# A change to a kernel

A Trainium2 kernel in raw Bass. Each change is traced through the code before it is run; then its result is given, and at the end why.

## The inputs

From the reference program:

~~~python
kernel_name = 'mk_lm_tower_d1_tok_ids256_r4_2d59cb'
~~~

The reference program's inputs, by name, type and shape:

~~~text
x: int32 [8, 1024]
L0_tok_turns: float32 [50257, 4]
L0_tok_poly_coeffs: float32 [4, 5, 64]
L0_attn_Wq: float32 [64, 512]
L0_attn_bq: float32 [512]
L0_attn_Wk: float32 [64, 512]
L0_attn_bk: float32 [512]
L0_attn_Wv: float32 [64, 512]
L0_attn_bv: float32 [512]
L0_attn_Wo: float32 [512, 64]
L0_attn_bo: float32 [64]
L0_ffn_ln1_w: float32 [64]
L0_ffn_ln2_w: float32 [64]
L0_ffn_wq: float32 [64, 64]
L0_ffn_wk: float32 [32, 64]
L0_ffn_wv: float32 [32, 64]
L0_ffn_wo: float32 [64, 64]
L0_ffn_router_w: float32 [8, 64]
L0_ffn_w1: float32 [8, 170, 64]
L0_ffn_w2: float32 [8, 64, 170]
L0_ffn_w3: float32 [8, 170, 64]
~~~

## The kernel

This version passes the check below. Parts that the changes do not touch are left out, as marked.

~~~python
import math
from contextlib import ExitStack
import concourse.bass as bass
from concourse import mybir
ALU = mybir.AluOpType
ACT = mybir.ActivationFunctionType
AX = mybir.AxisListType.X
F32 = mybir.dt.float32
BF16 = mybir.dt.bfloat16
I32 = mybir.dt.int32
P = 128
B, S, D = 8, 1024, 64
NT = B * S // P
TB = S // P
VOCAB, TURNS, DEGS = 50257, 4, 5
H = 8
NHEADS = B * H
PHI = (1.0 + math.sqrt(5.0)) / 2.0
C1 = PHI * math.sqrt(2.0) * 51.85
C2 = math.pi / PHI
ROUND = 1.5 * 2.0 ** 23
QSCALE = 1618.0 / (8.0 * 3.0)
EXPSCALE = 3.0 / (1618.0 * PHI * PHI)
TURN = C1 / (2.0 * math.pi)
EPS = 1e-5
def wait(eng, s, v):
    if not isinstance(v, int) or v > 0:
        eng.wait_ge(s, v)
def held(eng, s, v):
    if not isinstance(v, int) or v > 0:
        eng.wait_ge(s, v)
        eng.nop(nofuse=True)
def embed(nc, ident, hres, xT_dram, wvo, ids, turns, coeffs, Wv, bv, Wo, bo):
    with ExitStack() as ctx:
        def sb(name, shape, dt=F32):
            return ctx.enter_context(nc.sbuf_tensor(name, shape, dt))
        def sem(name):
            return ctx.enter_context(nc.semaphore(name))
# ... lines 39 to 63 left out
        ps_a = ctx.enter_context(nc.psum_tensor("ps_a", [P, 2, 512], F32))
        ps_e = ctx.enter_context(nc.psum_tensor("ps_e", [P, 2, 512], F32))
        ps_x = ctx.enter_context(nc.psum_tensor("ps_x", [P, 2, 1024], F32))
# ... lines 67 to 93 left out
        def _(pool):
            nc.gpsimd.memset(coef4[:], 0.0).then_inc(zeroed, 1)
            nc.gpsimd.memset(pw[:], 0.0).then_inc(zeroed, 1)
            pool.wait_ge(idx_ok, 1)
            for t in range(NT):
                nc.gpsimd.indirect_dma_start(
                    out=base[:, t, :], out_offset=None, in_=turns[:, :],
                    in_offset=bass.IndirectOffsetOnAxis(ap=idx[:, t:t + 1], axis=0)).then_inc(got, 16)
# ... lines 102 to 128 left out
        def _(dve):
# ... lines 130 to 140 left out
            dve.wait_ge(zeroed, 2)
            pv = pw[:, :, 0:TURNS * DEGS].rearrange("p n (t d) -> p n t d", d=DEGS)
            nc.vector.memset(pv[:, :, :, 0], 1.0).then_inc(pows, 1)
            nc.vector.tensor_tensor(pv[:, :, :, 1], rnd[:], sgn[:], ALU.mult).then_inc(pows, 1)
# ... lines 145 to 210 left out
def lattice(nc, ident, hres, xT_dram, wvo, Wq, bq, Wk, bk):
    RING = 4
    with ExitStack() as ctx:
        def sb(name, shape, dt=F32):
            return ctx.enter_context(nc.sbuf_tensor(name, shape, dt))
        def sem(name):
            return ctx.enter_context(nc.semaphore(name))
# ... lines 218 to 230 left out
        sinb = sb("sinb", [P, RING, S])
        mx = sb("mx", [P, 2, 2 * TB])
        nb = sb("nb", [P, 2, TB])
        ssum = sb("ssum", [P, TB])
        rs = sb("rs", [P, TB])
        negI = sb("negI", [P, P], BF16)
        halfpi = sb("halfpi", [P, 1])
        banks = ctx.enter_context(nc.psum_tensor("banks", [P, 7, 512], F32))
        outp = ctx.enter_context(nc.psum_tensor("outp", [P, 512], F32))
        names = ("consts loadq loadv projd qk_sb vald v_sb qk mags rounded kept factor filtered bias expd "
                 "recip weights weights2 turned xpose squared gauss agd cosd acd nned sined tmul av evac folded "
                 "outd").split()
        (consts, loadq, loadv, projd, qk_sb, vald, v_sb, qk, mags, rounded, kept, factor, filtered, bias,
         expd, recip, weights, weights2, turned, xpose, squared, gauss, agd, cosd, acd, nned, sined, tmul,
         av, evac, folded, outd) = (sem("l_" + n) for n in names)
        NTILE = 2 * TB
        NX = 2 * TB
        HALF = TB // 2
        STEPS = 44
        SCORE = [0, 1, 6, 8, 10, 13, 15, 18, 19, 21, 26, 28, 29, 33, 35, 38]
        ABS, RND, KEEP, FACT, FILT, BIAS = 1, 1, 2, 3, 4, 6
        EXP = [STEPS + o for o in [4, 5, 7, 8, 9, 13, 15, 16]]
        GAUSS = [STEPS + o for o in [12, 13, 15, 17, 18, 20, 22, 26]]
        SINE = [STEPS + o for o in [28, 30, 32, 35, 36, 39, 41, 43]]
        AV = [STEPS + o for o in [34, 37, 39, 42, 49, 51, 53, 58]]
        OUT = (AV[HALF - 1] + 1, AV[-1] + 1)
        FOLD, ADD = OUT[1] + 1, OUT[1] + 2
        PROJ, VAL, EV = (17, 23), 31 + STEPS, 2
        COS, MUL, RED, SIN, P3 = 1, 1, 3, 3, 4
        NORM, TURNS = 1, 3
        DVE_ROWS = (TB // 2 - 1, TB - 1)
        block = ctx.enter_context(nc.Block())
        def over_heads(eng, iteration):
            iteration(0, 0)
            iteration(1, 1)
            with eng.Fori(1, NHEADS // 2 - 1) as i:
                iteration(2 * i, 0)
                iteration(2 * i + 1, 1)
            for t in range(NHEADS - 2, NHEADS + 2):
                iteration(t, t % 2)
        def stages(t, par, s):
            for stage in (2, 1, 0):
                g = t - stage
                if not isinstance(g, int) or 0 <= g < NHEADS:
                    yield g, (par - stage) % 2, s + STEPS * stage
        def folds(g, p):
            if isinstance(g, int):
                return g // 2
            return (g - p) // 2
        def score_bank(n):
            return banks[:, n % 3]
        def turn_pair(k):
            return banks[:, 3 + k % 2 * 2:5 + k % 2 * 2]
        def pair(t):
            return t.rearrange("p (c n) -> p c n", n=512)
        @block.sync
        def _(sp):
            def tokens(t):
                return xT_dram[:, bass.ds((t // H) * S, S)]
            def load_q(t):
                if isinstance(t, int):
                    wait(sp, projd, 2 * t)
                else:
                    wait(sp, vald, t - 2)
                h = t % H
                sp.dma_start(x[0:D, :], tokens(t)).then_inc(loadq, 16)
                sp.dma_start(wqk[0:D, 0:D], Wq[:, bass.ds(h * D, D)]).then_inc(loadq, 16)
                sp.dma_start(wqk[0:D, D:P], Wk[:, bass.ds(h * D, D)]).then_inc(loadq, 16)
                sp.dma_start(wqk[D:D + 1, 0:D], bq.rearrange("(a n) -> a n", a=1)[:, bass.ds(h * D, D)]).then_inc(loadq, 16)
                sp.dma_start(wqk[D:D + 1, D:P], bk.rearrange("(a n) -> a n", a=1)[:, bass.ds(h * D, D)]).then_inc(loadq, 16)
            def load_v(t):
                if isinstance(t, int) and t + 3 > NHEADS:
                    wait(sp, vald, t)
                else:
                    wait(sp, projd, 2 * (t + 3))
                sp.dma_start(x[0:D, :], tokens(t)).then_inc(loadv, 16)
# ... lines 307 to 316 left out
        def _(pool):
# ... lines 318 to 330 left out
            def iteration(t, par):
                for s in range(STEPS):
                    for g, p, a in stages(t, par, s):
                        if a - P3 in SINE:
                            k = SINE.index(a - P3)
                            wait(pool, sined, TB * g + k + 1)
                            wait(pool, agd, TB * (g + 1))
                            nc.gpsimd.tensor_tensor(sinb[:, k % RING], sinb[:, k % RING], ag[:, k],
                                                    ALU.mult).then_inc(tmul, 1)
                        if a - NORM in EXP and EXP.index(a - NORM) not in DVE_ROWS:
                            j = EXP.index(a - NORM)
                            held(pool, recip, TB * g + j + 1)
                            nc.gpsimd.tensor_scalar(att[:, p, j], att[:, p, j], rs[:, j:j + 1], TURN,
                                                    ALU.mult, ALU.mult).then_inc(weights, 1)
                        if a - FACT in SCORE:
                            n = SCORE.index(a - FACT)
                            held(pool, kept, NTILE * g + n + 1)
                            nc.gpsimd.tensor_scalar(mag[:, n % 4], mag[:, n % 4], 1.0, PHI,
                                                    ALU.mult, ALU.add).then_inc(factor, 1)
                        if a - RND in SCORE:
                            n = SCORE.index(a - RND)
                            held(pool, mags, NTILE * g + n + 1)
                            held(pool, kept, NTILE * g + n - 3)
# ... lines 354 to 357 left out
        def _(act):
            act.wait_ge(consts, 7)
            def projections(g, p, c):
                wait(act, projd, 2 * g + c + 1)
                if c == 0:
                    wait(act, qk, NTILE * (g - 1))
                cols = slice(c * 512, (c + 1) * 512)
                rows = slice(p * D, (p + 1) * D)
                nc.scalar.activation(qT[rows, p, cols], outp[0:D], ACT.Copy, scale=QSCALE).then_inc(qk_sb, 1)
                nc.scalar.activation(kT[rows, p, cols], outp[D:P], ACT.Copy).then_inc(qk_sb, 1)
            projections(0, 0, 0)
            projections(0, 0, 1)
            def iteration(t, par):
                for s in range(STEPS):
                    for c in range(2):
                        if s == PROJ[c] + EV and (not isinstance(t, int) or t + 1 < NHEADS):
                            projections(t + 1, 1 - par, c)
                    for g, p, a in stages(t, par, s):
                        if a == VAL + EV:
                            wait(act, vald, g + 1)
                            wait(act, av, TB * g)
                            nc.scalar.activation(vo[:], outp[:].rearrange("p (t d) -> p t d", d=D),
                                                 ACT.Copy, scale=1.0 / TURN).then_inc(v_sb, 1)
                        if a in EXP:
                            j = EXP.index(a)
                            wait(act, bias, TB * g + j + 1)
                            nc.scalar.activation(att[:, p, j], att[:, p, j], ACT.Exp,
                                                 bias=nb[:, p, j:j + 1], scale=EXPSCALE,
                                                 accum_out=ssum[:, j:j + 1]).then_inc(expd, 1)
                        if a - COS in SINE:
                            k = SINE.index(a - COS)
                            wait(act, xpose, NX * g + TB + k + 1)
                            if k < RING:
                                wait(act, agd, TB * (g + 1) - RING + k + 1)
                            else:
                                wait(act, av, TB * g + k - RING + 1)
                            nc.scalar.activation(pair(work[:, k % RING]), turn_pair(k), ACT.Sin,
                                                 bias=halfpi[:, 0:1], scale=-C2 / TURN).then_inc(cosd, 1)
                        if a - SIN in SINE:
                            k = SINE.index(a - SIN)
                            wait(act, nned, TB * g + k + 1)
                            wait(act, av, TB * g + k - RING + 1)
                            nc.scalar.activation(pair(sinb[:, k % RING]), turn_pair(k), ACT.Sin,
                                                 scale=2.0 * math.pi * (1.0 - 2.0 ** -22)).then_inc(sined, 1)
                    for g, p, a in stages(t, par, s):
                        if a - 1 in GAUSS:
                            d = GAUSS.index(a - 1)
                            wait(act, xpose, NX * g + d + 1)
                            if d < RING:
                                wait(act, av, TB * g - RING + d + 1)
                            else:
                                wait(act, agd, TB * g + d - RING + 1)
                            nc.scalar.activation(pair(work[:, d % RING]), turn_pair(d), ACT.Square,
                                                 scale=1.0 / TURN).then_inc(squared, 1)
                    for g, p, a in stages(t, par, s):
                        if a - ABS in SCORE:
                            n = SCORE.index(a - ABS)
                            wait(act, qk, NTILE * g + n + 1)
                            wait(act, filtered, NTILE * g + n - 3)
                            nc.scalar.activation(mag[:, n % 4], score_bank(n), ACT.Abs).then_inc(mags, 1)
                    for g, p, a in stages(t, par, s):
                        if a - 1 in GAUSS:
                            d = GAUSS.index(a - 1)
                            wait(act, squared, TB * g + d + 1)
                            nc.scalar.activation(work[:, d % RING], work[:, d % RING], ACT.Exp,
                                                 scale=-1.0 / PHI).then_inc(gauss, 1)
            over_heads(act, iteration)
        @block.vector
        def _(dve):
            def iteration(t, par):
                for s in range(STEPS):
                    for g, p, a in stages(t, par, s):
                        if a - MUL in SINE:
                            k = SINE.index(a - MUL)
                            wait(dve, cosd, TB * g + k + 1)
                            nc.vector.tensor_tensor(pair(work[:, k % RING]), turn_pair(k), pair(work[:, k % RING]),
                                                    ALU.mult).then_inc(acd, 1)
                        if a in OUT:
                            half = OUT.index(a)
                            wait(dve, av, TB * g + HALF * (half + 1))
                            if p == 0:
                                nc.vector.tensor_copy(acc[:, half], outp[:]).then_inc(evac, 1)
                            else:
                                nc.vector.tensor_tensor(acc[:, half], outp[:], acc[:, half], ALU.add).then_inc(evac, 1)
                        if a == ADD and p == 1:
                            wait(dve, folded, folds(g, p) + 1)
                            hv = hres[:, bass.ds((g // H) * TB, TB), :]
                            nc.vector.tensor_tensor(hv, outp[:].rearrange("p (t d) -> p t d", d=D), hv,
                                                    ALU.add).then_inc(outd, 1)
                        if a - NORM in EXP:
                            j = EXP.index(a - NORM)
                            wait(dve, expd, TB * g + j + 1)
                            nc.vector.reciprocal(rs[:, j:j + 1], ssum[:, j:j + 1]).then_inc(recip, 1)
                    for g, p, a in stages(t, par, s):
                        if a - 2 in GAUSS:
                            d = GAUSS.index(a - 2)
                            wait(dve, gauss, TB * g + d + 1)
                            wait(dve, tmul, TB * (g - 1) + d + 1)
                            nc.vector.tensor_tensor(pair(ag[:, d]), turn_pair(d), pair(work[:, d % RING]),
                                                    ALU.mult).then_inc(agd, 1)
                        if a - NORM in EXP and EXP.index(a - NORM) in DVE_ROWS:
                            j = EXP.index(a - NORM)
                            wait(dve, recip, TB * g + j + 1)
                            nc.vector.tensor_scalar(att[:, p, j], att[:, p, j], rs[:, j:j + 1], TURN,
                                                    ALU.mult, ALU.mult).then_inc(weights2, 1)
                        if a - TURNS in EXP:
                            j = EXP.index(a - TURNS)
                            if j in DVE_ROWS:
                                wait(dve, weights2, 2 * g + j // 4 + 1)
                            else:
                                wait(dve, weights, (TB - 2) * g + j + 1 - j // 4)
                            wait(dve, nned, TB * g)
                            nc.vector.tensor_scalar(nturn[:, j], att[:, p, j], ROUND, -ROUND,
                                                    ALU.add, ALU.add).then_inc(turned, 1)
                    for g, p, a in stages(t, par, s):
                        if a - KEEP in SCORE:
                            n = SCORE.index(a - KEEP)
                            wait(dve, rounded, NTILE * g + n + 1)
                            nc.vector.scalar_tensor_tensor(mag[:, n % 4], near[:, n % 4], 1.0, mag[:, n % 4],
                                                           ALU.mult, ALU.is_gt).then_inc(kept, 1)
                        if a - FILT in SCORE:
                            n = SCORE.index(a - FILT)
                            u, cols = n // 2, slice(n % 2 * 512, (n % 2 + 1) * 512)
                            wait(dve, factor, NTILE * g + n + 1)
# ... lines 482 to 484 left out
                            nc.vector.tensor_tensor_reduce(
                                att[:, p, u, cols], mag[:, n % 4], score_bank(n), 1.0,
                                mx[:, p, n - 1:n] if n % 2 else -3.0e38, ALU.mult, ALU.max,
                                mx[:, p, n:n + 1]).then_inc(filtered, 1)
                        if a - BIAS in SCORE and SCORE.index(a - BIAS) % 2 == 1:
                            n = SCORE.index(a - BIAS)
                            u = n // 2
                            wait(dve, filtered, NTILE * g + n + 1)
# ... lines 493 to 496 left out
        def _(pe):
            pe.wait_ge(consts, 7)
            def project(g, p, c):
                wait(pe, loadq, 80 * (g + 1))
                if c == 0:
                    wait(pe, evac, 2 * (g - 2))
                    wait(pe, outd, folds(g - 2, p))
                else:
                    wait(pe, qk_sb, 4 * g + 2)
                nc.tensor.matmul(outp[:], wqk[:], x[:, c * 512:(c + 1) * 512], start=True, stop=True).then_inc(projd, 1)
            project(0, 0, 0)
            project(0, 0, 1)
            def fill(g, p, k):
                half = k // HALF
                wait(pe, weights, (TB - 2) * g + (TB // 2 - 1) * (half + 1))
                wait(pe, weights2, 2 * g + half + 1)
                for c in range(2):
                    kt = 2 * k % TB + c
                    for i in range(4):
                        mm = nc.tensor.matmul(turn_pair(k)[:, c, i * P:(i + 1) * P],
                                              att[:, p, 4 * half + i, kt * P:(kt + 1) * P], ident[:],
                                              is_transpose=True, start=(i == 0), stop=(i == 3), skip_group_check=True)
                mm.then_inc(xpose, 1)
            def iteration(t, par):
                for s in range(STEPS):
                    for g, p, a in stages(t, par, s):
                        if a - RED in SINE:
                            k = SINE.index(a - RED)
                            half = k // HALF
                            wait(pe, acd, TB * g + k + 1)
# ... lines 527 to 534 left out
                    for g, p, a in stages(t, par, s):
                        if a in GAUSS:
                            d = GAUSS.index(a)
                            if d < 2:
                                wait(pe, sined, TB * (g - 1) + 7 + d)
                            else:
                                wait(pe, agd, TB * g + d - 1)
                            fill(g, p, d)
                        if a in SINE:
                            k = SINE.index(a)
                            if k < 2:
                                wait(pe, agd, TB * g + 7 + k)
                            else:
                                wait(pe, sined, TB * g + k - 1)
                            fill(g, p, k)
                        if a in SCORE:
                            n = SCORE.index(a)
                            if n < 2:
                                wait(pe, qk_sb, 4 * (g + 1))
# ... lines 554 to 557 left out
                    for g, p, a in stages(t, par, s):
                        if a in AV:
                            k = AV.index(a)
                            half = k // HALF
                            wait(pe, acd, TB * g + k + 1)
# ... lines 563 to 573 left out
                            mm.then_inc(av, 1)
                        if a == FOLD and p == 1:
                            wait(pe, evac, 2 * g + 2)
                            for j in range(TB):
# ... lines 578 to 580 left out
                            mm.then_inc(folded, 1)
                        if a == VAL:
                            wait(pe, loadv, 16 * (g + 1))
                            last = isinstance(g, int) and g + 2 >= NHEADS
# ... lines 585 to 591 left out
                    for c in range(2):
                        if s == PROJ[c] and (not isinstance(t, int) or t + 1 < NHEADS):
                            project(t + 1, 1 - par, c)
            over_heads(pe, iteration)
NH, NKV, HD = 4, 2, 16
NE, HID = 8, 170
NC = -(-NE * HID // P)
PAIRS = [(e, j) for e in range(NE) for j in range(HID * e // P, (HID * (e + 1) - 1) // P + 1)]
LAG = 2
EPS_RMS = 1e-6
def causal(nc, ident, hres, x2, wqk4, wvT, woT, ln1, cosT, sinT):
    with ExitStack() as ctx:
        def sb(name, shape, dt=F32):
            return ctx.enter_context(nc.sbuf_tensor(name, shape, dt))
        UNITS = [(qt, h) for qt in range(TB) for h in range(NH)]
        NU = len(UNITS)
# ... lines 608 to 616 left out
        mask = sb("c_mask", [P, S])
# ... lines 618 to 626 left out
        pr = sb("c_pr", [P, 4, S])
        prT = sb("c_prT", [P, 2 * NH, S])
        nm = sb("c_nm", [P, 2, NU])
# ... lines 630 to 632 left out
        sc = ctx.enter_context(nc.psum_tensor("c_sc", [P, 2, S], F32))
        pt = ctx.enter_context(nc.psum_tensor("c_pt", [P, 3, 512], F32))
        yp = ctx.enter_context(nc.psum_tensor("c_yp", [P, 512], F32))
        names = ("w_in zeroed consts wmul ln sqd rooted scaled xT xT_sb proj cosd sind roped pt_done pt_sb pt_sb2 "
                 "sc_done vd v_sb maxed expd yd yT_sb wd w_sb summed spread recip normed wo_add").split()
        (w_in, zeroed, consts, wmul, ln, sqd, rooted, scaled, xT, xT_sb, proj, cosd, sind, roped, pt_done, pt_sb, pt_sb2,
         sc_done, vd, v_sb, maxed, expd, yd, yT_sb, wd, w_sb, summed, spread, recip, normed,
         wo_add) = (ctx.enter_context(nc.semaphore("c_" + n)) for n in names)
        TURN_AT, APPLY_AT = 3, 5
        OUT_AT, WO_AT, ADD_AT = APPLY_AT, APPLY_AT + 1, APPLY_AT + 2
        TAIL = ADD_AT + 1
        ROPE = {17: "q", 19: 0, 21: 1, 23: 2, 25: 3, 27: "k"}
        PIECES = {9: "x", 13: "p0", 15: "p1", 17: "p2", 19: "p3", 21: "v"}
        SEQUENCE = [x for n in range(NU) for x in [n] + ([PIECES[n]] if n in PIECES else [])]
        SLOT = {kind: i % 2 for i, kind in enumerate(PIECES.values())}
        assert all(SEQUENCE.index(kind) % 2 == s for kind, s in SLOT.items()) and len(SEQUENCE) % 2 == 0
        def score_slot(n):
            return SEQUENCE.index(n) % 2
        def parts(n):
            return UNITS[n][0] // 4 + 1
        TURNS_OF = [(n, g) for n in range(NU) for g in range(parts(n))]
        NR = len(TURNS_OF)
        assert NR % 3 == 0
        def turned(b, n, g=None):
            return NR * b + TURNS_OF.index((n, parts(n) - 1 if g is None else g)) + 1
        def by_act(n, g):
            return TURNS_OF.index((n, g)) % 3 == 2
        def moved(b, n, g):
            k = TURNS_OF.index((n, g)) + 1
            return NR // 3 * 2 * b + k - k // 3, NR // 3 * b + k // 3
        def bank(n, g):
            return pt[:, TURNS_OF.index((n, g)) % 3]
        def at(b, n, lag):
            return (b, n - lag) if n >= lag else (b - 1, n - lag + NU)
        def steps(b):
            return TAIL if isinstance(b, int) and b == B else NU
        def pieces(b):
            return not isinstance(b, int) or b + 1 < B
        def exists(b):
            return not isinstance(b, int) or 0 <= b < B
        def over_batches(eng, body):
            body(0, 0)
            with eng.Fori(1, B // 2) as i:
                body(2 * i - 1, 1)
                body(2 * i, 0)
            body(B - 1, (B - 1) % 2)
            body(B, B % 2)
        block = ctx.enter_context(nc.Block())
        @block.sync
        def _(sp):
            for dst, src in ((wqk[:], wqk4), (wv[:], wvT), (cs[:], cosT), (sn[:], sinT),
                             (lnw[:], ln1.rearrange("(p a) -> p a", a=1))):
                sp.dma_start(dst, src).then_inc(w_in, 16)
            sp.wait_ge(zeroed, 1)
            for h in range(NH):
                sp.dma_start(wo[32 * h:32 * h + HD, :], woT[h * HD:(h + 1) * HD, :]).then_inc(w_in, 16)
            sp.wait_ge(w_in, 144)
        @block.gpsimd
        def _(pool):
            nc.gpsimd.memset(wo[:], 0.0).then_inc(zeroed, 1)
            nc.gpsimd.memset(v[:], 0.0).then_inc(consts, 1)
            nc.gpsimd.memset(mask[:], 0.0).then_inc(consts, 1)
            pool.wait_ge(consts, 2)
            nc.gpsimd.affine_select(out=mask[:, S - P:S], in_=mask[:, S - P:S], compare_op=ALU.is_ge, fill=-1e30,
# ... lines 697 to 703 left out
            def rope(b, par, part):
                if part == "q":
                    held(pool, sind, 2 * b + 1)
                    nc.gpsimd.tensor_tensor(q_r[:], q_r[:], q_s[:], ALU.add).then_inc(summed, 1)
                elif part == "k":
                    held(pool, sind, 2 * b + 2)
                    nc.gpsimd.tensor_tensor(k_r[:, par], k_r[:, par], k_s[:], ALU.add).then_inc(roped, 1)
                else:
                    held(pool, summed, b + 1)
                    nc.gpsimd.tensor_scalar(q_h[:, par, part], q_r[:], own[:, part:part + 1], 1.0,
                                            ALU.mult, ALU.mult).then_inc(spread, 1)
            for part in ROPE.values():
                rope(0, 0, part)
            def body(b, par):
                for n in range(steps(b)):
                    if exists(b):
                        w = (UNITS[n][0] + 1) * P
                        held(pool, recip, NU * b + n + 1)
                        nc.gpsimd.tensor_scalar(pr[:, n % 4, 0:w], pr[:, n % 4, 0:w], rs[:, par, n:n + 1], 1.0,
                                                ALU.mult, ALU.mult).then_inc(normed, 1)
                    if n == ADD_AT and exists(b - 1):
# ... lines 725 to 732 left out
        def _(act):
# ... lines 734 to 741 left out
            def tokens_out(b):
                wait(act, xT, b + 1)
                wait(act, proj, 4 * b)
                wait(act, vd, b)
                nc.scalar.activation(xsT[:], sc[0:D, SLOT["x"]], ACT.Copy).then_inc(xT_sb, 1)
            def values_out(b, par):
                wait(act, vd, b + 1)
                nc.scalar.activation(v[:, par, :, 0:HD],
                                     sc[:, SLOT["v"], 0:TB * NKV * HD].rearrange("p (n d) -> p n d", d=HD),
                                     ACT.Copy).then_inc(v_sb, 1)
            act.wait_ge(consts, 6)
            tokens_out(0)
            values_out(0, 0)
            def body(b, par):
                for n in range(steps(b)):
                    if exists(b):
                        wait(act, maxed, NU * b + n + 1)
                        w = (UNITS[n][0] + 1) * P
                        nc.scalar.activation(pr[:, n % 4, 0:w], pr[:, n % 4, 0:w], ACT.Exp,
                                             bias=nm[:, par, n:n + 1], scale=-1.0,
                                             accum_out=sm[:, par, n:n + 1]).then_inc(expd, 1)
                    tb, tn = at(b, n, TURN_AT)
                    if exists(tb):
                        for g in range(parts(tn)):
                            if by_act(tn, g):
                                wid = min(UNITS[tn][0] + 1 - 4 * g, 4) * P
                                wait(act, pt_done, turned(tb, tn, g))
                                wait(act, yd, TB * tb + tn // NH - 1)
# ... lines 770 to 783 left out
        def _(dve):
# ... lines 785 to 811 left out
            def scale_tokens(b):
                wait(dve, xT, b)
                nc.vector.tensor_tensor(xs[:], x2[:, bass.ds(b * TB, TB), :],
                                        rinv[:, bass.ds(b * TB, TB)].unsqueeze(2).to_broadcast([P, TB, D]),
                                        ALU.mult).then_inc(scaled, 1)
            def table(b, par, i):
                dst, tab, done = ((q_r[:], cs, cosd), (q_s[:], sn, sind), (k_r[:, par], cs, cosd),
                                  (k_s[:], sn, sind))[i]
                wait(dve, proj, 4 * b + i + 1)
                wait(dve, roped, b)
                nc.vector.tensor_tensor(dst, sc[:, SLOT["p%d" % i]], tab[:], ALU.mult).then_inc(done, 1)
            scale_tokens(0)
            for i in range(4):
                table(0, 0, i)
            dve.wait_ge(consts, 6)
            def body(b, par):
                for n in range(steps(b)):
                    if exists(b):
                        w = (UNITS[n][0] + 1) * P
                        wait(dve, sc_done, NU * b + n + 1)
                        if n >= 4 or exists(b - 1):
                            wait(dve, pt_done, turned(*at(b, n, 4)))
                        dve.nop(nofuse=True)
                        nc.vector.tensor_tensor_reduce(
                            pr[:, n % 4, 0:w], sc[:, score_slot(n), 0:w], mask[:, S - w:S], -1.0, 3.0e38,
                            ALU.add, ALU.min, nm[:, par, n:n + 1]).then_inc(maxed, 1)
                    if pieces(b) and n + 1 in PIECES and PIECES[n + 1] == "x":
                        scale_tokens(b + 1)
                    if pieces(b) and PIECES.get(n, "")[:1] == "p":
                        table(b + 1, 1 - par, int(PIECES[n][1]))
                    tb, tn = at(b, n, TURN_AT)
                    if exists(tb):
                        for g in range(parts(tn)):
                            if not by_act(tn, g):
                                wid = min(UNITS[tn][0] + 1 - 4 * g, 4) * P
                                wait(dve, pt_done, turned(tb, tn, g))
                                wait(dve, yd, TB * tb + tn // NH - 1)
                                nc.vector.tensor_copy(prT[:, tn % (2 * NH), g * 512:g * 512 + wid],
                                                      bank(tn, g)[:, 0:wid]).then_inc(pt_sb, 1)
                    if exists(b):
                        wait(dve, expd, NU * b + n + 1)
                        nc.vector.reciprocal(rs[:, par, n:n + 1], sm[:, par, n:n + 1]).then_inc(recip, 1)
                    if n == ADD_AT and exists(b - 1):
                        wait(dve, wd, b)
# ... lines 856 to 860 left out
        def _(pe):
            pe.wait_ge(wmul, 3)
            pe.wait_ge(consts, 6)
            def freed(b, item):
                if isinstance(item, int):
                    wait(pe, maxed, NU * b + item + 1)
                else:
                    s, count = {"x": (xT_sb, b + 1), "p0": (cosd, 2 * b + 1), "p1": (sind, 2 * b + 1),
                                "p2": (cosd, 2 * b + 2), "p3": (sind, 2 * b + 2), "v": (v_sb, b + 1)}[item]
                    wait(pe, s, count)
            def piece(b, kind):
                if kind == "x":
                    wait(pe, scaled, b + 1)
                    pe.nop(nofuse=True)
                    for t in range(TB):
                        mm = nc.tensor.transpose(sc[0:D, SLOT["x"], t * P:(t + 1) * P], xs[:, t, :], ident[:])
                    mm.then_inc(xT, 1)
                elif kind == "v":
                    for t in range(TB):
                        mm = nc.tensor.matmul(sc[:, SLOT["v"], t * NKV * HD:(t + 1) * NKV * HD],
                                              xsT[:, t * P:(t + 1) * P], wv[:], start=True, stop=True)
                    mm.then_inc(vd, 1)
                else:
# ... lines 884 to 886 left out
                    for c in range(2):
                        mm = nc.tensor.matmul(sc[:, SLOT[kind], c * 512:(c + 1) * 512], wqk[:, int(kind[1])],
                                              xsT[:, c * 512:(c + 1) * 512], start=True, stop=True)
                    mm.then_inc(proj, 1)
            PREPARE = list(PIECES.values())
# ... lines 892 to 895 left out
            def body(b, par):
                last = {score_slot(n): (b - 1, n) for n in (NU - 2, NU - 1)}
                if isinstance(b, int) and b == 0:
                    last = {SLOT[kind]: (0, kind) for kind in ("p3", "v")}
                for n in range(steps(b)):
                    if exists(b):
                        if n == 0:
                            wait(pe, spread, NH * (b + 1))
                            wait(pe, roped, b + 1)
                        freed(*last[score_slot(n)])
                        pe.nop(nofuse=True)
                        qt, h = UNITS[n]
                        s = sc[:, score_slot(n)]
                        for c in range(0, (qt + 1) * P, 512):
                            e = min(c + 512, (qt + 1) * P)
                            mm = nc.tensor.matmul(s[:, c:e], q_h[:, par, h, qt * P:(qt + 1) * P], k_r[:, par, c:e],
                                                  start=True, stop=True, skip_group_check=True)
                        mm.then_inc(sc_done, 1)
                        last[score_slot(n)] = (b, n)
                    if n in PIECES and pieces(b):
                        freed(*last[SLOT[PIECES[n]]])
# ... lines 917 to 920 left out
                    if exists(tb):
                        wait(pe, normed, NU * tb + tn + 1)
                        for g in range(parts(tn)):
# ... lines 924 to 928 left out
                            pe.nop(nofuse=True)
                            for i in range(min(UNITS[tn][0] + 1 - 4 * g, 4)):
                                mm = nc.tensor.transpose(bank(tn, g)[:, i * P:(i + 1) * P],
                                                         pr[:, tn % 4, (4 * g + i) * P:(4 * g + i + 1) * P], ident[:])
                            mm.then_inc(pt_done, 1)
                    if n == WO_AT and exists(b - 1):
# ... lines 935 to 961 left out
def experts(nc, ident, hres, x3, router, w1T, w3T, w2T, ln2, out):
    with ExitStack() as ctx:
        def sb(name, shape, dt=F32):
            return ctx.enter_context(nc.sbuf_tensor(name, shape, dt))
# ... lines 966 to 989 left out
        hp = ctx.enter_context(nc.psum_tensor("e_hp", [P, 3, 2, 512], F32))
        op = ctx.enter_context(nc.psum_tensor("e_op", [P, 2, 512], F32))
        names = ("w_in ranked wmul rm sqd rooted scaled xTd xT_sb logit routed lexp hpd silud hhd opd woutd added "
                 "out_dma wsplit xsplit").split()
        (w_in, ranked, wmul, rm, sqd, rooted, scaled, xTd, xT_sb, logit, routed, lexp, hpd, silud, hhd, opd, woutd,
         added, out_dma, wsplit, xsplit) = (ctx.enter_context(nc.semaphore("e_" + n)) for n in names)
        NU = 2 * NC
        NR = 22
        DOWN = [2 * ((HID * (e + 1) - 1) // P) + 1 + LAG for e in range(NE)]
        WEIGH = [n + 1 for n in DOWN]
        PIECES = {4: "x", 8: "l"}
        SEQUENCE = [x for n in range(NU) for x in [n] + ([PIECES[n]] if n in PIECES else [])]
        SLOT = {x: i % 3 for i, x in enumerate(SEQUENCE)}
        assert len(SEQUENCE) % 3 == 0
        def at(b, n, table):
            for e, m in enumerate(table):
                if m % NU == n:
                    yield (b - m // NU, e)
        def exists(b):
            return not isinstance(b, int) or 0 <= b < B
        def steps(b):
            return max(WEIGH) % NU + 1 if isinstance(b, int) and b == B else NU
        def pieces(b):
            return not isinstance(b, int) or b + 1 < B
        def over_batches(eng, body):
            body(0, 0)
            with eng.Fori(1, B // 2) as i:
                body(2 * i - 1, 1)
                body(2 * i, 0)
            body(B - 1, (B - 1) % 2)
            body(B, B % 2)
# ... lines 1021 to 1028 left out
            def store(b):
                wait(sp, added, NE * (b + 1))
                sp.dma_start(out_v[bass.ds(b, 1)].rearrange("a p t d -> (a p) t d"),
                             hres[:, bass.ds(b * TB, TB), :]).then_inc(out_dma, 16)
# ... lines 1033 to 1037 left out
        def _(pool):
            nc.gpsimd.iota(rank_i[:], pattern=[[0, TB], [-1, NE]], base=NE, channel_multiplier=0).then_inc(ranked, 1)
            def add(b):
                for e in range(NE):
                    held(pool, woutd, NE * b + e + 1)
                    held(pool, added, NE * b + e)
                    hv = hres[:, bass.ds(b * TB, TB), :]
                    nc.gpsimd.tensor_tensor(hv, hv, wout[:, e % 2], ALU.add).then_inc(added, 1)
            add(0)
            with pool.Fori(1, B) as b:
                add(b)
# ... lines 1049 to 1053 left out
            def tokens_out(b, par):
                wait(act, xTd, b + 1)
                wait(act, logit, b)
                wait(act, xsplit, 5 * b)
                nc.scalar.activation(xT[:], hp[:, SLOT["x"]].rearrange("p a n -> p (a n)"),
                                     ACT.Copy).then_inc(xT_sb, 1)
            def exponentials(b):
                wait(act, routed, NR * b + 2)
                nc.scalar.activation(prob[:], prob[:], ACT.Exp).then_inc(lexp, 1)
            tokens_out(0, 0)
            exponentials(0)
            def body(b, par):
                for n in range(steps(b)):
                    if exists(b):
                        wait(act, hpd, NU * b + n + 1)
                        wait(act, hhd, NU * b + n - 1)
                        nc.scalar.activation(sl[:, n % 2], hp[:, SLOT[n], 0], ACT.Silu).then_inc(silud, 1)
                    if pieces(b) and PIECES.get(n) == "x":
                        tokens_out(b + 1, 1 - par)
                    if pieces(b) and PIECES.get(n - 2) == "l":
                        exponentials(b + 1)
            over_batches(act, body)
        @block.vector
        def _(dve):
# ... lines 1078 to 1104 left out
            def scale_tokens(b):
                wait(dve, xTd, b)
                for twice in range(2):
                    nc.vector.tensor_tensor(xs[:, :, twice], x3[:, bass.ds(b * TB, TB), :],
                                            rinv[:, bass.ds(b * TB, TB)].unsqueeze(2).to_broadcast([P, TB, D]),
                                            ALU.mult).then_inc(scaled, 1)
            def split_tokens(b, par):
                def part(n, ins):
                    ins.then_inc(xsplit, 1)
                    wait(dve, xsplit, 5 * b + n)
                wait(dve, xT_sb, b + 1)
                part(1, nc.vector.tensor_copy(xparts[:, 0], xT[:]))
                part(2, nc.vector.tensor_tensor(xrest[:], xT[:], xparts[:, 0], ALU.subtract))
                part(3, nc.vector.tensor_copy(xparts[:, 1], xrest[:]))
                nc.vector.tensor_copy(xp[up, par, 0], xparts[up, 0])
                nc.vector.tensor_copy(xp[low, par, 0], xparts[low, 1])
                nc.vector.tensor_copy(xp[low, par, 1], xparts[low, 0]).then_inc(xsplit, 1)
                part(5, nc.vector.tensor_tensor(xp[up, par, 1], xrest[up], xparts[up, 1], ALU.subtract))
            V = nc.vector
            def wide(x):
                return x[:].unsqueeze(2).to_broadcast([P, TB, NE])
            def did(b, step, ins):
                ins.then_inc(routed, 1)
                wait(dve, routed, NR * b + step)
            def logits_in(b):
                lg = hp[:, SLOT["l"], 0, 0:TB * NE].rearrange("p (t e) -> p t e", e=NE)
                wait(dve, logit, b + 1)
                did(b, 1, V.tensor_reduce(c1[:], lg, AX, ALU.max))
                did(b, 2, V.tensor_tensor(prob[:], lg, wide(c1), ALU.subtract))
            def normalize(b):
                wait(dve, lexp, b + 1)
                did(b, 3, V.tensor_reduce(c2[:], prob[:], AX, ALU.add))
                did(b, 4, V.reciprocal(c3[:], c2[:]))
                did(b, 5, V.tensor_tensor(prob[:], prob[:], wide(c3), ALU.mult))
            def choose(b, first, m, hot, c):
                did(b, first, V.tensor_reduce(m[:], prob[:], AX, ALU.max))
                did(b, first + 1, V.tensor_tensor(tmp[:], prob[:], wide(m), ALU.is_equal))
                did(b, first + 2, V.tensor_tensor(tmp[:], tmp[:], rank[:], ALU.mult))
                did(b, first + 3, V.tensor_reduce(c[:], tmp[:], AX, ALU.max))
                did(b, first + 4, V.tensor_tensor(hot[:], tmp[:], wide(c), ALU.is_equal))
            def choose_first(b):
                choose(b, 6, m1, hot1, c1)
                did(b, 11, V.scalar_tensor_tensor(out=prob[:], in0=hot1[:], scalar=-4.0, in1=prob[:],
                                                  op0=ALU.mult, op1=ALU.add))
            def choose_second(b):
                choose(b, 12, m2, hot2, c2)
            def weights_of(b, par):
                did(b, 17, V.scalar_tensor_tensor(out=c3[:], in0=m1[:], scalar=1e-9, in1=m2[:], op0=ALU.add,
                                                  op1=ALU.add))
                did(b, 18, V.reciprocal(c1[:], c3[:]))
                V.tensor_tensor(m1[:], m1[:], c1[:], ALU.mult)
                did(b, 19, V.tensor_tensor(m2[:], m2[:], c1[:], ALU.mult))
                did(b, 20, V.tensor_tensor(hot1[:], hot1[:], wide(m1), ALU.mult))
                did(b, 21, V.tensor_tensor(hot2[:], hot2[:], wide(m2), ALU.mult))
                did(b, 22, V.tensor_tensor(wts[:, par], hot1[:], hot2[:], ALU.add))
# ... lines 1160 to 1166 left out
            def body(b, par):
                for n in range(steps(b)):
                    if exists(b):
                        wait(dve, silud, NU * b + n + 1)
                        wait(dve, opd, NE * (b - 1) + min((n // 2 * P + P - 1) // HID + 1, NE))
                        nc.vector.tensor_tensor(hh[:, n // 2, n % 2 * 512:(n % 2 + 1) * 512], hp[:, SLOT[n], 1],
                                                sl[:, n % 2], ALU.mult).then_inc(hhd, 1)
# ... lines 1174 to 1201 left out
            def freed(b, item):
                if item == "x":
                    wait(pe, xT_sb, b + 1)
                elif item == "l":
                    wait(pe, routed, NR * b + 2)
                else:
                    wait(pe, hhd, NU * b + item + 1)
# ... lines 1209 to 1263 left out
def tower(nc, a, out):
    with ExitStack() as ctx:
        ident = ctx.enter_context(nc.sbuf_tensor("ident", [P, P], F32))
        hres = ctx.enter_context(nc.sbuf_tensor("hres", [P, NT, D], F32))
        wvo = ctx.enter_context(nc.sbuf_tensor("wvo", [D + 1, H * D], F32))
        xT_dram = nc.dram_tensor("xT_dram", (D, B * S), F32, kind="Internal").ap()
        made = ctx.enter_context(nc.semaphore("made"))
        with nc.Block() as block:
            @block.gpsimd
            def _(pool):
                nc.gpsimd.memset(ident[:], 0.0).then_inc(made, 1)
                pool.wait_ge(made, 1)
                nc.gpsimd.affine_select(out=ident[:], in_=ident[:], compare_op=ALU.not_equal, fill=1.0,
                                        base=0, pattern=[[-1, P]], channel_multiplier=1).then_inc(made, 1)
                pool.wait_ge(made, 2)
# ... lines 1279 to 1282 left out
        x2 = ctx.enter_context(nc.sbuf_tensor("x2", [P, NT, D], F32))
        causal(nc, ident, hres, x2, a["wqk4"], a["wvT"], a["woT"], a["L0_ffn_ln1_w"], a["cosT"], a["sinT"])
        experts(nc, ident, hres, x2, a["routerT"], a["w1T"], a["w3T"], a["w2T"], a["L0_ffn_ln2_w"], out)
_INS = ["x", "L0_tok_turns", "L0_tok_poly_coeffs", "L0_attn_Wq", "L0_attn_bq", "L0_attn_Wk", "L0_attn_bk",
# ... lines 1287 to 1289 left out
    def spread(w, heads, swap):
        o = _np.zeros((D, P), w.dtype)
        for h in range(NH):
            r = w[heads[h] * HD:(heads[h] + 1) * HD]
            if swap:
                r = _np.concatenate([r[HD // 2:], r[:HD // 2]])
            o[:, 32 * h:32 * h + HD] = r.T
        return o
# ... lines 1298 to 1305 left out
    def hid(n):
        w = _np.asarray(inputs["L0_ffn_" + n])
        o = _np.zeros((D, NC * P), w.dtype)
        o[:, :NE * HID] = w.transpose(2, 0, 1).reshape(D, NE * HID)
        return o
# ... lines 1311 to 1323 left out
def kernel(**inputs):
# ... lines 1325 to 1331 left out
    for name, a in given.items():
        a = _np.ascontiguousarray(a)
        arrays[f"in_{name}"] = a
        aps[name] = nc.dram_tensor(f"in_{name}", a.shape, _mybir.dt.from_np(a.dtype), kind="ExternalInput").ap()
    out = nc.dram_tensor("out", (B, S, D), _mybir.dt.float32, kind="ExternalOutput").ap()
# ... lines 1337 to 1340 left out
~~~

## The check

Each version is built for the chip and then run in the instruction-level simulator with its race detector on. The run must end, and the outputs must be finite and agree with the reference within bounds. A version can fail by a data race, a semaphore race, a deadlock, NaN or inf, wrong values, a read of memory that it has not written, or a refusal by the build. The simulator fills memory that was never written with NaN and refuses most reads of bytes that still belong to an earlier tile.

## Change 1, to the kernel above

~~~diff
--- before.py
+++ after.py
@@ -833,8 +833,8 @@
                             wait(dve, pt_done, turned(*at(b, n, 4)))
                         dve.nop(nofuse=True)
                         nc.vector.tensor_tensor_reduce(
-                            pr[:, n % 4, 0:w], sc[:, score_slot(n), 0:w], mask[:, S - w:S], -1.0, 3.0e38,
-                            ALU.add, ALU.min, nm[:, par, n:n + 1]).then_inc(maxed, 1)
+                            pr[:, n % 4, 0:w], sc[:, score_slot(n), 0:w], mask[:, S - w:S], 1.0, -3.0e38,
+                            ALU.add, ALU.max, nm[:, par, n:n + 1]).then_inc(maxed, 1)
                     if pieces(b) and n + 1 in PIECES and PIECES[n + 1] == "x":
                         scale_tokens(b + 1)
                     if pieces(b) and PIECES.get(n, "")[:1] == "p":
~~~

### Trace

1. The diff has one hunk, in the `causal` vector block, on the `tensor_tensor_reduce` of `body`. The scale goes from `-1.0` to `1.0`, the seed from `3.0e38` to `-3.0e38`, and the reducing op from `ALU.min` to `ALU.max`. The operands stay `pr[:, n % 4, 0:w]`, `sc[:, score_slot(n), 0:w]`, `mask[:, S - w:S]` and `nm[:, par, n:n + 1]`. The semaphore stays `maxed`, +1. No PSUM bank, shape or index changes.

2. Ordering: does the instruction still have its waits? Before it stand `wait(dve, sc_done, NU * b + n + 1)`, the `pt_done` wait for the slot used four units earlier, and `dve.nop(nofuse=True)`. At b=0, n=0 the waited value is 1. At n=4 the `pt_done` wait is `turned(0, 0)` = 1. With NU = 8*4 = 32, b=7, n=31 waits for `sc_done` 256. Byte footprints and `maxed` counts are the same as before, so the hunk creates no new race, semaphore race or deadlock.

3. Legality: `sc` is the only PSUM tensor input and `mask` is in SBUF, which meets the Trainium skill's PSUM page: a VectorE instruction may take at most one tensor input from PSUM. The form with scale 1.0, seed `-3.0e38` and `ALU.max` also appears in `lattice`, there with `ALU.mult` as the first op, on the same engine. `ALU.add` was already the first op here. The seed is finite in fp32. Nothing points to a refusal.

4. What does the instruction compute? Its arguments are out, in0, in1, scale, seed, op0, op1 and accumulator.
Before: pr = -(sc + mask), and nm = min(3e38, all pr) = -max(sc + mask).
After: pr = sc + mask, and nm = max(-3e38, all pr) = +max(sc + mask).
Both results change sign. The seed suits the new op, so the maximum itself is right.

5. Who consumes pr and nm? On the scalar engine, after `wait(act, maxed, NU * b + n + 1)`, stands
`nc.scalar.activation(pr[:, n % 4, 0:w], pr[:, n % 4, 0:w], ACT.Exp, bias=nm[:, par, n:n + 1], scale=-1.0, accum_out=sm[:, par, n:n + 1])`.
The Trainium skill's ScalarE page gives `func(scale * in + bias)`. With M the row maximum of s + mask:
before, exp(-1 * -(s + mask) - M) = exp(s + mask - M), at most 1;
after, exp(-1 * (s + mask) + M) = exp(M - (s + mask)), at least 1.
The hunk leaves this activation alone, so its `scale=-1.0` no longer matches its input.

6. Is the exponent merely wrong, or does it overflow? The mask is zeroed over [P, S], and `affine_select` on `mask[:, S - P:S]` fills with `-1e30`. Its pattern is partly left out, but the causal use makes it mask keys beyond the query on the diagonal block. Take b=0, n=0: UNITS[0] = (0, 0), w = 128, and the mask slice is `mask[:, 896:1024]`, the filled block itself. On partition 0, column 0 is open and columns 1 to 127 carry -1e30. There pr = s - 1e30, which is about -1e30, while M is the ordinary score s0. The exponent argument is about +1e30, far above the fp32 limit of roughly 88 for exp, so the element becomes +inf. Only partition 127 has no masked column.

7. A middle unit, n=16: qt=4, w = 640, mask columns 384:1024. Columns 384 to 895 are zero and the last 128 hold the diagonal fill, so the same overflow occurs. At n=31, w = 1024 and again the last 128 columns hold it. Every unit of every batch is affected.

8. Does anything downstream remove the infinity? `accum_out` makes `sm` +inf. Vector `reciprocal(rs, sm)` gives 0. Pool then runs `tensor_scalar(pr..., rs[:, par, n:n + 1], 1.0, ALU.mult, ALU.mult)`: inf * 0 = NaN on the masked columns and 0 on the open ones. PE transposes `pr` against `ident`. `prT` feeds the value matmul, whose exact lines are left out; its result goes through `wo` and into `hres`, which `store` sends to `out`. No printed clamp or select stands between.

9. Could the value instead stay finite? That would need exp to saturate below infinity. The Trainium skill gives exp(+Inf) as +Inf but does not print the high-saturation result. Were it finite, the weights would still be inverted, favouring the masked and the lowest scores, and the output would be wrong. Overflow to inf is by far the likelier.

10. Forecast: synchronisation and legality hold, and the sign flip is made on the producer only. The first fault is inf in the Exp of unit 0 of batch 0, certain on every schedule, followed by NaN after the normalisation. Finite wrong values are the distant second possibility.

Verdict before the run: it produces NaN or inf (chance of passing: 2 in 100).

### Result

The version produced NaN or inf.

~~~text
NonfiniteError: dt.float32@c_pr_set:[[4096, 128], [1, 128]]_acted has 8128 nonfinite elements, 49.609375%
~~~

## Trying a fix

Step 6 found it. `c_pr_set` is `pr`: row step 4096 is 4 * S, and [1, 128] is w = 128. Partition p has 127 - p masked columns, 8128 altogether, or 49.609375% of 16384. `Exp` needs scale 1.0 and a bias of minus the maximum.

~~~diff
--- before.py
+++ after.py
@@ -635,8 +635,8 @@
         yp = ctx.enter_context(nc.psum_tensor("c_yp", [P, 512], F32))
         names = ("w_in zeroed consts wmul ln sqd rooted scaled xT xT_sb proj cosd sind roped pt_done pt_sb pt_sb2 "
-                 "sc_done vd v_sb maxed expd yd yT_sb wd w_sb summed spread recip normed wo_add").split()
+                 "sc_done vd v_sb maxed expd yd yT_sb wd w_sb summed spread recip normed wo_add negd").split()
         (w_in, zeroed, consts, wmul, ln, sqd, rooted, scaled, xT, xT_sb, proj, cosd, sind, roped, pt_done, pt_sb, pt_sb2,
          sc_done, vd, v_sb, maxed, expd, yd, yT_sb, wd, w_sb, summed, spread, recip, normed,
-         wo_add) = (ctx.enter_context(nc.semaphore("c_" + n)) for n in names)
+         wo_add, negd) = (ctx.enter_context(nc.semaphore("c_" + n)) for n in names)
         TURN_AT, APPLY_AT = 3, 5
         OUT_AT, WO_AT, ADD_AT = APPLY_AT, APPLY_AT + 1, APPLY_AT + 2
@@ -756,8 +756,8 @@
                 for n in range(steps(b)):
                     if exists(b):
-                        wait(act, maxed, NU * b + n + 1)
+                        wait(act, negd, NU * b + n + 1)
                         w = (UNITS[n][0] + 1) * P
                         nc.scalar.activation(pr[:, n % 4, 0:w], pr[:, n % 4, 0:w], ACT.Exp,
-                                             bias=nm[:, par, n:n + 1], scale=-1.0,
+                                             bias=nm[:, par, n:n + 1], scale=1.0,
                                              accum_out=sm[:, par, n:n + 1]).then_inc(expd, 1)
                     tb, tn = at(b, n, TURN_AT)
@@ -836,4 +836,7 @@
                             pr[:, n % 4, 0:w], sc[:, score_slot(n), 0:w], mask[:, S - w:S], 1.0, -3.0e38,
                             ALU.add, ALU.max, nm[:, par, n:n + 1]).then_inc(maxed, 1)
+                        wait(dve, maxed, NU * b + n + 1)
+                        nc.vector.tensor_scalar(nm[:, par, n:n + 1], nm[:, par, n:n + 1], -1.0, 1.0,
+                                                ALU.mult, ALU.mult).then_inc(negd, 1)
                     if pieces(b) and n + 1 in PIECES and PIECES[n + 1] == "x":
                         scale_tokens(b + 1)
~~~

The exponent becomes (s + mask) - M, at most 0, and masked elements become 0. The vector engine waits for its own reduction before it negates `nm`, and `Exp` waits for `negd`, which also follows the write of `pr`. The counts of `maxed` stay, so the bank waits on the tensor engine hold. One added semaphore and a left-out use of `nm` are small risks. Chance of passing: 93 in 100.

The patched version passed the check.

The run confirms that negating `nm` between the reduction and `Exp`, with `scale=1.0`, removes the overflow, and that the `negd` order is accepted; the patched version was not run on a chip. It cures the fault and keeps the whole change. It adds order: the vector engine waits for its own reduction, and `Exp` also waits for the added negation.

## Why change 1 failed

The deciding rule is the activation's out = func(scale * in + bias), from the Trainium skill's ScalarE page; the sign mismatch comes from the code. Before the change, `scale=-1.0` met a negated `pr` and a negated maximum in `nm`, so the argument was never above 0.

A chip would be harmed too (not run): even if exp stayed finite there, the weights would be inverted towards masked and low scores.

The trace in hindsight. The forecast was right, and by the real cause. Step 5 decided it by setting the new signs of `pr` and `nm` against the untouched `scale=-1.0`, and step 6 carried it to the masked elements.

Step 6 rested on the partly left-out `affine_select` pattern; the count of nonfinite elements now supports it. The run stopped at the output of `Exp`, so step 8's path to NaN was never reached. Step 8 also says too much for one row: partition 127 has no masked column, as step 6 says, so its `sm` need not be +inf. Step 9's doubt about a finite saturation is settled for the simulator only. No second fault showed once the patched version passed.

To carry over. When a change flips the sign of a reduction's stored output and accumulator, put both new signs into the consuming activation's func(scale * in + bias), and evaluate it at a masked element as well as at the row maximum.
